# A change to a kernel

A Trainium2 kernel in Tile for eight cores. Each change is traced through the code before it is run; then its result is given, and at the end why.

## The inputs

From the reference program:

~~~python
kernel_name = 'mk_adaln_ffn_d1_seqx_r4_4272a4'
~~~

The reference program's inputs, by name, type and shape, before any split over the cores:

~~~text
x: bfloat16 [128, 64, 1024]
cond_128: bfloat16 [128, 128]
L0_cond_W0: bfloat16 [128, 128]
L0_cond_b0: bfloat16 [128]
L0_cond_W1: bfloat16 [128, 128]
L0_cond_b1: bfloat16 [128]
L0_cond_W2: bfloat16 [128, 8]
L0_cond_b2: bfloat16 [8]
L0_cond_weight: bfloat16 [8, 64, 64, 1]
L0_cond_bias_k: bfloat16 [8, 64]
L0_ffn_router_weight: bfloat16 [64, 1024]
L0_ffn_router_bias: bfloat16 [64]
L0_ffn_expert_bias: bfloat16 [64, 1024]
~~~

## The kernel

This version passes the check below.

~~~python
from concourse import bass, mybir
from concourse.libnrt import PhysicalAddress, get_dma_mask_from_physical, logical_to_physical_core_id
BF16 = mybir.dt.bfloat16
F32 = mybir.dt.float32
AF = mybir.ActivationFunctionType
OP = mybir.AluOpType
X = mybir.AxisListType.X
R = 8
T = 8
def input_shard_spec():
    ax = ("core_a", "core_b", "hbm")
    return {"x": (ax, None, None), "cond_128": (ax, None)}
def kernel(tc, ins, outs):
    nc = tc.nc
    PE, DVE, ACT, POOL, SP = nc.tensor, nc.vector, nc.scalar, nc.gpsimd, nc.sync
    out = outs[0]
    xr = ins["x"][:, :, :].rearrange("(t b) i h -> t (b i) h", b=2)
    outr = out[:, :, :].rearrange("(r t b) i h -> r t (b i) h", r=R, b=2)
    from contextlib import ExitStack
    with ExitStack() as es:
        cp = es.enter_context(tc.sbuf_pool(name="cp", bufs=1))
        wk = es.enter_context(tc.sbuf_pool(name="wk", bufs=2))
        ps_t = es.enter_context(tc.psum_pool(name="ps_t", bufs=2))
        ps_s = es.enter_context(tc.psum_pool(name="ps_s", bufs=4))
        ps_o = es.enter_context(tc.psum_pool(name="ps_o", bufs=2))
        first2 = cp.tile([128, 2, 1024], BF16, name="first2")
        recvt = [[cp.tile([128, 1024], BF16, name=f"recv{t}_{i}") for i in range(0 if t else 2, R - 1)] for t in range(T)]
        recv = [[r[:] for r in rr] for rr in recvt]
        recv[0] = [first2[:, 0], first2[:, 1]] + recv[0]
        xt = [cp.tile([128, 1024], BF16, name=f"xt{t}") for t in range(T)]
        ot = [cp.tile([128, 1024], BF16, name=f"ot{t}") for t in range(T)]
        cond = cp.tile([16, 128], BF16, name="cond")
        W0 = cp.tile([128, 128], BF16, name="W0")
        W1 = cp.tile([128, 128], BF16, name="W1")
        W2 = cp.tile([128, 8], BF16, name="W2")
        b0 = cp.tile([1, 128], BF16, name="b0")
        b1 = cp.tile([1, 128], BF16, name="b1")
        b2 = cp.tile([1, 8], BF16, name="b2")
        WK = cp.tile([128, 4, 64], BF16, name="WK")
        bk = cp.tile([8, 64], BF16, name="bk")
        rs9 = cp.tile([9, 64], BF16, name="rs9")
        brow0 = cp.tile([9, 2, 64], BF16, name="brow0")
        brows = cp.tile([9, T - 1, 2, 64], BF16, name="brows")
        Rn = cp.tile([128, 512], BF16, name="Rn")
        EB = cp.tile([65, 1024], BF16, name="EB")
        ident = cp.tile([128, 128], BF16, name="ident")
        later = cp.tile([1, 1024], BF16, name="later")
        delta = cp.tile([128, 16], BF16, name="delta")
        onesm = cp.tile([128, 128], BF16, name="onesm")
        ATbd = cp.tile([128, T, 2, 16, 4], BF16, name="ATbd")
        row = lambda ap: ap.rearrange("(z p) -> z p", z=1)
        ET = mybir.EngineType
        def sm(shape, dt=F32):
            return ps_s.tile(shape, dt, name="sm", tag="sm")
        def wt(shape, name, dt=F32):
            return wk.tile(shape, dt, name=name, tag=name)
        def x_half(t, g):
            pT = ps_t.tile([128, 4, 128], BF16, name="pT", tag="pT")
            for c in range(4):
                PE.transpose(pT[:, c, :], xt[t][:, (4 * g + c) * 128:(4 * g + c + 1) * 128], ident[:])
            return pT
        def x_router(xT, lo, hi, pX):
            for c in range(lo, hi):
                PE.matmul(pX[:], xT[:, c, :], RT[:, c % 4, :, c // 4], start=(c == 0), stop=(c == 7))
        halves = [(0, 512), (512, 1024)]
        cols0 = [(0, 288), (288, 576), (576, 800), (800, 1024)]
        first = cols0[2][0]
        def mix(t):
            pO = [ps_o.tile([128, 512], F32, name="pO", tag="pO") for _ in range(2)]
            if t == 0:
                pO += [sm([128, 512]) for _ in range(2)]
            for q, (lo, hi) in zip(pO, cols0 if t == 0 else halves):
                PE.matmul(q[:, 0:hi - lo], AT2(t), xt[t][:, lo:hi], start=True, stop=False)
            return pO
        def bias_row(t):
            pW = sm([65, 128])
            PE.matmul(
                pW[64:65, :], onesm[0:8, 0:1], (brows[0:8, t - 1] if t else brow0[0:8]).rearrange("p a o -> p (a o)"),
                start=True, stop=True)
            return pW
        def AT2(t):
            return ATbd[:, t].rearrange("p a o g -> p (a o g)")
        es.enter_context(tc.manual_schedule(engines={ET.PE, ET.DVE, ET.Activation, ET.SP, ET.Pool}))
        if True:
            POOL.dma_start(out=b0[:], in_=row(ins["L0_cond_b0"][:]))
            POOL.dma_start(out=b1[:], in_=row(ins["L0_cond_b1"][:]))
            DVE.memset(onesm[:], 1.0)
            DVE.memset(ident[:], 1.0)
            POOL.affine_select(ident[:], ident[:], [[-1, 128]], OP.is_equal, 0.0, base=0, channel_multiplier=1)
            POOL.dma_start(out=b2[:], in_=row(ins["L0_cond_b2"][:]))
            POOL.dma_start(out=bk[:], in_=ins["L0_cond_bias_k"][:, :])
            POOL.dma_start(out=rs9[8:9, :], in_=row(ins["L0_ffn_router_bias"][:]))
            POOL.memset(EB[64:65, :], 1.0)
            nc.scalar.preload_act_table(AF.Gelu)
            SP.dma_start(out=cond[:], in_=ins["cond_128"][:, :])
            SP.dma_start(out=W0[:], in_=ins["L0_cond_W0"][:, :])
            SP.dma_start(out=W1[:], in_=ins["L0_cond_W1"][:, :])
            SP.dma_start(out=Rn[:], in_=ins["L0_ffn_router_weight"][:, :].rearrange("e (g j) -> (e g) j", g=2))
            SP.dma_start(out=W2[:], in_=ins["L0_cond_W2"][:, :])
            for h in range(2):
                SP.dma_start(out=xt[0][:, 512 * h:512 * h + 512], in_=xr[0][:, 512 * h:512 * h + 512])
            SP.dma_start(
                out=WK[:], in_=ins["L0_cond_weight"][:, :, :, :].rearrange("k (o g) i z -> (k o) g (i z)", g=4))
            SP.dma_start(out=xt[1][:], in_=xr[1])
            SP.dma_start(out=EB[0:64, :], in_=ins["L0_ffn_expert_bias"][:, :])
            for t in range(2, T):
                SP.dma_start(out=xt[t][:], in_=xr[t])
            DVE.memset(ATbd[:], 0.0)
            DVE.memset(brow0[:], 1.0)
            DVE.memset(brows[:], 1.0)
            DVE.tensor_reduce(delta[:], ident[:].rearrange("p (k o) -> p o k", k=8), X, OP.max)
            pair = cp.tile([128, 64], BF16, name="pair")
            DVE.tensor_reduce(pair[:], ident[:].rearrange("p (e g) -> p e g", g=2), X, OP.max)
            pc = sm([128, 16], BF16)
            PE.transpose(pc[:], cond[:], ident[0:16, 0:16])
            condT = cp.tile([128, 16], BF16, name="condT")
            DVE.tensor_copy(condT[:], pc[:])
            p1 = sm([128, 16])
            PE.matmul(p1[:], b0[:], onesm[0:1, 0:16], start=True, stop=False)
            PE.matmul(p1[:], W0[:], condT[:], start=False, stop=True)
            h1 = cp.tile([128, 16], BF16, name="h1")
            ACT.activation(h1[:], p1[:], AF.Gelu)
            p2 = sm([128, 16])
            PE.matmul(p2[:], W1[:], h1[:], start=True, stop=False)
            PE.matmul(p2[:], b1[:], onesm[0:1, 0:16], start=False, stop=True)
            h2 = cp.tile([128, 16], BF16, name="h2")
            ACT.activation(h2[:], p2[:], AF.Gelu)
            nc.scalar.preload_act_table(AF.Exp)
            RT = cp.tile([128, 4, 64, 2], BF16, name="RT")
            pR = sm([128, 4, 64, 2], BF16)
            for c in range(4):
                PE.transpose(pR[:, c].rearrange("p e g -> p (e g)"), Rn[:, c * 128:(c + 1) * 128], ident[:])
            rsh = cp.tile([128, 1], F32, name="rsh")
            DVE.tensor_reduce(rsh[:], Rn[:], X, OP.add)
            rshb = cp.tile([128, 1], BF16, name="rshb")
            DVE.tensor_copy(rshb[:], rsh[:])
            p3 = sm([16, 8])
            PE.matmul(p3[:], h2[:], W2[:], start=True, stop=False)
            PE.matmul(p3[:], onesm[0:1, 0:16], b2[:], start=False, stop=True)
            DVE.tensor_copy(RT[:], pR[:])
            am = cp.tile([16, 1], F32, name="am")
            DVE.tensor_reduce(am[:], p3[:], X, OP.max, negate=True)
            ae = cp.tile([16, 8], F32, name="ae")
            asum = cp.tile([16, 1], F32, name="asum")
            ACT.activation(ae[:], p3[:], AF.Exp, bias=am[:, 0:1], accum_out=asum[:])
            xT = wt([128, 8, 128], "xT", BF16)
            pq = [pool.tile([128, 2, 128], BF16, name=n, tag=n) for pool, n in ((ps_t, "pT"), (ps_o, "pO")) for _ in range(2)]
            for c in range(8):
                PE.transpose(pq[c // 2][:, c % 2], xt[0][:, c * 128:(c + 1) * 128], ident[:])
            DVE.tensor_copy(xT[:, 0:2], pq[0][:])
            ACT.copy(xT[:, 2:4], pq[1][:])
            ACT.copy(xT[:, 4:6], pq[2][:])
            ar = cp.tile([16, 1], F32, name="ar")
            DVE.reciprocal(ar[:], asum[:])
            attr = cp.tile([16, 8, 16], BF16, name="attr")
            DVE.tensor_scalar(attr[:], ae[:].unsqueeze(2).to_broadcast([16, 8, 16]), ar[:, 0:1], None, OP.mult)
            DVE.tensor_copy(xT[:, 6:8], pq[3][:])
            pSK = ps_t.tile([8, 80], F32, name="pT", tag="pT")
            pS, pK = pSK[:, 0:64], pSK[:, 64:80]
            PE.matmul(pS, rshb[:].to_broadcast([128, 8]), pair[:], start=True, stop=True)
            pX = ps_t.tile([128, 64], F32, name="pT", tag="pT")
            x_router(xT, 0, 4, pX)
            pB = sm([128, 16])
            PE.matmul(pB[:], attr[:].rearrange("p k o -> p (k o)"), ident[0:16, 0:16], start=True, stop=True)
            ACT.copy(rs9[0:8, :], pS)
            PE.matmul(pK, attr[:, :, 0], ident[0:16, 0:16], start=True, stop=True)
            attD = cp.tile([128, 2, T, 16], BF16, name="attD")
            def spread(lo, hi):
                DVE.tensor_tensor(
                    attD[:, :, lo:hi], delta[:].unsqueeze(1).unsqueeze(1).to_broadcast([128, 2, hi - lo, 16]),
                    pB[:].rearrange("p (t a) -> p a t", a=2)[:, :, lo:hi].unsqueeze(3).to_broadcast(
                        [128, 2, hi - lo, 16]), OP.mult)
            def experts(lo, hi):
                pA = {a: sm([128, 4, hi - lo, 16]) for a in (0, 1)}
                for a in pA:
                    for g in range(4):
                        PE.matmul(
                            pA[a][64 * a:64 * a + 64, g], WK[:, g], attD[:, a, lo:hi], start=True, stop=True)
                return pA
            def experts_out(pA, lo, hi, ev):
                for a in pA:
                    h = slice(64 * a, 64 * a + 64)
                    ev[a](ATbd[h, lo:hi, a], pA[a][h].rearrange("p g t o -> p t o g"))
            spread(0, 1)
            x_router(xT, 4, 8, pX)
            pA = experts(0, 1)
            DVE.tensor_tensor(
                brow0[0:8], pK[:, 0:2].unsqueeze(2).to_broadcast([8, 2, 64]),
                bk[:].unsqueeze(1).to_broadcast([8, 2, 64]), OP.mult)
            attK = cp.tile([8, T, 2], BF16, name="attK")
            ACT.copy(attK[:], pK.rearrange("p (t a) -> p t a", a=2))
            spread(1, T)
            xR = wt([128, 64], "xR", BF16)
            ACT.copy(xR[:], pX[:])
            experts_out(pA, 0, 1, (ACT.copy, DVE.tensor_copy))
            pL = sm([128, 64])
            pL2 = ps_t.tile([128, 64], F32, name="pT", tag="pT")
            for q in (pL, pL2):
                PE.matmul(q[:], brow0[:].rearrange("p a o -> p (a o)"), rs9[:], start=True, stop=False)
            pW = bias_row(0)
            for q in (pL, pL2):
                PE.matmul(q[:], AT2(0), xR[:], start=False, stop=True)
            POOL.tensor_tensor(
                brows[0:8], attK[:, 1:T].unsqueeze(3).to_broadcast([8, T - 1, 2, 64]),
                bk[:].unsqueeze(1).unsqueeze(1).to_broadcast([8, T - 1, 2, 64]), OP.mult)
            for t in range(T):
                nxt = t + 1 < T
                if t == 0:
                    pT = x_half(1, 0)
                pO = mix(t)
                if t:
                    pW = bias_row(t)
                if t == 0:
                    L, L2 = pL, pL2
                else:
                    L = L2 = wt([128, 64], "L")
                    DVE.tensor_copy(L[:], pL[:])
                nm = wt([128, 1], "nm")
                DVE.tensor_reduce(nm[:], L[:], X, OP.max, negate=True)
                m8 = wt([128, 8], "m8")
                DVE.max(m8[:], L[:])
                p8 = wt([128, 8], "p8")
                s8 = wt([128, 1], "s8")
                ACT.activation(p8[:], m8[:], AF.Exp, bias=nm[:, 0:1], accum_out=s8[:])
                p = wt([128, 64], "p")
                ACT.activation(p[:], L2[:], AF.Exp, bias=nm[:, 0:1])
                if nxt:
                    xT = wt([128, 8, 128], "xT", BF16)
                    if t:
                        pT = x_half(t + 1, 0)
                    ACT.copy(xT[:, 0:4], pT[:])
                    if t:
                        pT = x_half(t + 1, 1)
                        ACT.copy(xT[:, 4:8], pT[:])
                lr = wt([128, 64], "lr")
                DVE.match_replace(lr[:], m8[:], L[:], -3.0e38)
                msk = wt([128, 64], "msk")
                DVE.tensor_tensor(msk[:], L[:], lr[:], OP.not_equal)
                r8 = wt([128, 1], "r8")
                DVE.reciprocal(r8[:], s8[:])
                wq = wt([128, 64], "wq", BF16)
                DVE.scalar_tensor_tensor(wq[:], p[:], r8[:, 0:1], msk[:], OP.mult, OP.mult)
                s = wt([128, 1], "s")
                DVE.tensor_reduce(s[:], p[:], X, OP.add)
                rs = wt([128, 1], "rs")
                DVE.reciprocal(rs[:], s[:])
                PE.matmul(pW[0:64, :], wq[:], ident[:], start=True, stop=True)
                wT = wt([65, 128], "wT", BF16)
                DVE.tensor_copy(wT[:], pW[:])
                ws = wt([128, 1], "ws")
                DVE.tensor_tensor(ws[:], s8[:], rs[:], OP.mult)
                if t == 0:
                    pT = x_half(1, 1)
                    ACT.copy(xT[:, 4:8], pT[:])
                    ys = []
                    for q in (0, 2, 1, 3):
                        lo, hi = cols0[q]
                        pq = pO[q][:, 0:hi - lo]
                        PE.matmul(pq, wT[:], EB[:, lo:hi], start=False, stop=True)
                        if q < 2:
                            DVE.scalar_tensor_tensor(
                                ot[t][:, lo:hi], pq, ws[:, 0:1], xt[t][:, lo:hi], OP.mult, OP.add)
                        else:
                            y = wt([128, hi - lo], f"y{q}", BF16)
                            ys.append(y)
                            ACT.activation(y[:], pq, AF.Copy, scale=ws[:, 0:1])
                    for y, (lo, hi) in zip(ys, cols0[2:]):
                        DVE.tensor_tensor(ot[t][:, lo:hi], y[:], xt[t][:, lo:hi], OP.add)
                else:
                    for h in range(2):
                        sl = slice(512 * h, 512 * h + 512)
                        PE.matmul(pO[h][:], wT[:], EB[:, sl], start=False, stop=True)
                        DVE.scalar_tensor_tensor(
                            ot[t][:, sl], pO[h][:], ws[:, 0:1], xt[t][:, sl], OP.mult, OP.add)
                if t == 0:
                    pA = experts(1, 3)
                    experts_out(pA, 1, 3, (ACT.copy, ACT.copy))
                if nxt:
                    pX = sm([128, 64])
                    x_router(xT, 0, 8, pX)
                    xR = wt([128, 64], "xR", BF16)
                    ACT.copy(xR[:], pX[:])
                    pL = sm([128, 64])
                    PE.matmul(pL[:], brows[:, t].rearrange("p a o -> p (a o)"), rs9[:], start=True, stop=False)
                    PE.matmul(pL[:], AT2(t + 1), xR[:], start=False, stop=True)
                if t == 1:
                    pA = experts(3, T)
                    experts_out(pA, 3, T, (ACT.copy, ACT.copy))
        whole = [(0, 1024)]
        def sent(t, i):
            if t == 0 and i < 3:
                return [cols0[0], cols0[1], (first, 1024)]
            if t == 0 and i == 3:
                return [(0, first), (first, 1024)]
            if 0 < t < 3 and i < 5:
                return halves
            return whole
        def groups(*senders):
            return [(g, whole[0]) for g in senders]
        shared = [
            [([0, 1], c) for c in cols0[:2] + [(first, 1024)]] + groups([2], [3], [4], [5], [6]),
            groups([0], [1], [2, 3], [4], [5, 6]),
            groups([0, 1], [2, 3], [4], [5, 6]),
            groups([0, 1, 2], [3, 4], [5, 6]),
            groups([0, 1, 2, 3], [4, 5, 6]),
            groups([0, 1, 2, 3], [4, 5, 6]),
            groups([0, 1, 2, 3, 4, 5, 6]),
            groups([0, 1, 2, 3, 4, 5, 6]),
        ]
        base = [sum(len(g) for g in shared[:t]) for t in range(T)]
        n_sems = sum(len(g) for g in shared)
        with tc.collective(
            replica_groups=[list(range(R))], shared_outs=[first2[:]] + [r[:] for rr in recvt for r in rr], sems=n_sems,
        ) as cc:
            for arm in tc.SwitchCoreId([mybir.EngineType.Pool, mybir.EngineType.SP], n=256):
                lg = arm.logical
                rank = lg % R
                par = arm.node_id_4 & 1
                root = PhysicalAddress.from_phys(logical_to_physical_core_id(lg - rank, par, trn_type="TRN2"))
                def mask_of(r):
                    src = logical_to_physical_core_id(lg - rank + r, par, trn_type="TRN2")
                    return get_dma_mask_from_physical(src, root.phys)
                near = [r for r in range(1, R) if mask_of(r) == 0xFFFF]
                far = [r for r in range(1, R) if r not in near]
                order = near[:2] + far[:3] + near[2:] + far[3:]
                if rank == 0:
                    cc.wait_entry_barrier(synchronizes=[])
                    def own(t, cols):
                        for lo, hi in cols:
                            SP.dma_start(out=outr[0, t][:, lo:hi], in_=ot[t][:, lo:hi])
                    own(0, [(0, first), (first, 1024)])
                    n0, n1 = near[:2]
                    for t in range(T):
                        if t > 2:
                            own(t, whole)
                        for k, (grp, (lo, hi)) in enumerate(shared[t]):
                            if t < 2 and k == len(shared[t]) - 1:
                                own(t + 1, halves[:1])
                            pair01 = t == 0 and grp == [0, 1]
                            cc.wait_inc(
                                cc.sems[base[t] + k],
                                sum(bin(mask_of(order[i])).count("1") for i in grp for u, v in sent(t, i)
                                    if lo <= u and v <= hi),
                                acquire=[first2[:, :, lo:hi]] if pair01 else [recv[t][i][:, lo:hi] for i in grp])
                            if pair01:
                                SP.dma_start(
                                    out=outr[n0:n1 + 1:n1 - n0, 0, :, lo:hi].rearrange("r p h -> p r h"),
                                    in_=first2[:, :, lo:hi])
                                continue
                            for i in grp:
                                SP.dma_start(out=outr[order[i], t][:, lo:hi], in_=recv[t][i][:, lo:hi])
                        if t < 2:
                            own(t + 1, halves[1:])
                else:
                    i = order.index(rank)
                    for t in range(T):
                        if t < 2 and i >= 5:
                            POOL.tensor_copy(later[:], ot[t][0:1, :])
                        for u, v in sent(t, i):
                            (k,) = [k for k, (grp, (lo, hi)) in enumerate(shared[t]) if i in grp and lo <= u and v <= hi]
                            cc.remote_dma(
                                recv[t][i][:, u:v], ot[t][:, u:v],
                                remote_sem=cc.sems[base[t] + k],
                                pid=root.pnc, routing_id=root.rid, dma_engine_mask=mask_of(rank),
                            )
~~~

## The check

Each version is built for the chip and then run in the instruction-level simulator with its race detector on. The run must end, and the outputs must be finite and agree with the reference within bounds. A version can fail by a data race, a semaphore race, a deadlock, NaN or inf, wrong values, a read of memory that it has not written, or a refusal by the build. The simulator fills memory that was never written with NaN and refuses most reads of bytes that still belong to an earlier tile. Tile gives a tile its slot at its first write; tiles of one tag take their slots in the order in which the code first writes them, while other ready work may be reordered; a deadlock over slots is found when the kernel is built.

## Change 1, to the kernel above

~~~diff
--- before.py
+++ after.py
@@ -363,3 +363,6 @@
                                 remote_sem=cc.sems[base[t] + k],
                                 pid=root.pnc, routing_id=root.rid, dma_engine_mask=mask_of(rank),
                             )
+        for t in range(T):
+            for grp, (lo, hi) in shared[t]:
+                DVE.memset(recv[t][grp[0]][0:1, lo:lo + 1], 0.0)
~~~

### Trace

1. The diff has one hunk. After the `with tc.collective(...)` block, at the indentation of that `with` and inside the `ExitStack`, a loop over t and `shared[t]` issues `DVE.memset(recv[t][grp[0]][0:1, lo:lo+1], 0.0)`. It touches partition 0, one bf16 column, of the receive buffers (`first2`, `recvt`). No PSUM, pool tag, allocation or named semaphore changes.

2. Indices. `recv[0]` is two views of `first2` plus i=2..6, seven entries. `recvt[1]` to `recvt[7]` have seven each. The largest `grp[0]` is 6, at t=0. The groups number 8,5,4,3,2,2,1,1, so 26 memsets. At t=0 the first three go to `recv[0][0]` at columns 0, 288 and 576; the rest use column 0. At t=7 there is one, on `recv[7][0]`. All are in bounds, and no two name the same element.

3. Operand legality. Each is an SBUF write by VectorE, shape [1,1], starting at partition 0. Byte offsets within a row are 0, 576 and 1152, multiples of 2, which meets the element alignment the Trainium skill's SBUF page asks for. A memset has no tensor input, so neither the two-quadrant hazard nor an unwritten read arises.

4. Do `recv`, `shared`, `lo` and `hi` hold the right objects afterwards? `recv` and `shared` are not rebound in the arms. `t`, `grp`, `lo` and `hi` are set afresh by the new loops. The tiles sit in `cp`, bufs=1, each under its own name, and `es` is still open, so no bytes have passed to another tile.

5. Rank 0: can a peer's remote write land after the memset? Take the first trip, `pair01` with columns (0,288). The sum counts one piece from each of senders 0 and 1. `near` means mask 0xFFFF, 16 bits each, so the wait is for 32, if `order[0]` and `order[1]` are near, which the passing code's `n0, n1 = near[:2]` already needs. The memset byte, column 0 of sender 0, is inside that piece. The third trip covers (576,1024), and the memset at 576 is inside it.

6. Middle trip: t=1, group [2,3]. Both senders have i<5 and send `halves`, so the sum runs over four pieces, all with the same semaphore `base[1]+2`. Last trip: t=7, group 0..6, one whole piece each. In every group the wait value equals every increment its senders can give, so passing it means all data has landed; the DMA page of the Trainium skill says only the full count means that. No remote write into the 26 bytes is outstanding once SP has passed the waits.

7. Rank 0: is the memset ordered after the local reads? SP issues `SP.dma_start(out=outr[order[i], t][:, lo:hi], in_=recv[t][i][:, lo:hi])` and, for the pair, a read of `first2[:, :, lo:hi]`. Those DMAs only start on the queue; completion is later. DVE is not among the switch's engines and could run ahead if nothing held it. A value of 0 written early would reach `out`, or the detector would report a race.

8. What closes that is dependency tracking. `in_=recv[t][i]` is an ordinary tile access, and the memset writes the same tile, a write-after-read. Tile records accesses per tile and emits the semaphore for DMA completion. `manual_schedule` appears to fix issue order; the kernel has no hand-written waits for its ordinary work, such as DVE writing `ot` and SP in the arm reading it, so semaphores are still generated under it. The same tracking applies from arm to following code. The code that joins the arms is not printed, so this rests on the general rule.

9. The chain is then: remote write, semaphore, SP wait with `acquire=[recv...]`, SP DMA read, its completion, DVE memset. Every link is ordered.

10. Ranks 1 to 7. `cc.remote_dma(recv[t][i]...)` names the local handle, but the bytes land on `root`. Local `recv` receives nothing from anyone, so the local memset collides with nothing. If the handle is counted as a local write, the memset merely waits for the send.

11. Deadlock? DVE's memsets are the last DVE work. `ot` and everything the arms need is issued earlier on DVE, so no arm waits on a memset.

12. Values: nothing reads `recv` after the memsets, so outputs stay as before.

13. Weighing up: the riskiest access is the memset of `recv[t][grp[0]]` on rank 0 against SP's output DMAs. It is closed by the tracked read `in_=recv[t][i][:, lo:hi]`, and for the peers by the full-count `cc.wait_inc`. A data race through an untracked switch exit remains the main alternative. The forecast is that the version passes.

Verdict before the run: it passes the check (chance of passing: 69 in 100).

### Result

The version passed the check.

## Why change 1 passed

A near version read memory that it had not written, or went out of bounds:

~~~text
concourse.bass_interp.WorkerFailure: Worker process crashed during simulation: 5 (exit code 1), 6 (exit code 1)
Worker 5 raised RuntimeError: Attempt to read data for sbuf tensor first2_109 (id: 6) accessed memory that's uninitialized
(The other workers' errors are in this exception's `raised`, and on stderr.)
~~~

From that version to this one:

~~~diff
--- before.py
+++ after.py
@@ -364,6 +364,5 @@
                                 pid=root.pnc, routing_id=root.rid, dma_engine_mask=mask_of(rank),
                             )
-        seen = cp.tile([1, n_sems], BF16, name="seen")
         for t in range(T):
-            for k, (grp, (lo, hi)) in enumerate(shared[t]):
-                DVE.tensor_copy(seen[:, base[t] + k:base[t] + k + 1], recv[t][grp[-1]][0:1, lo:lo + 1])
+            for grp, (lo, hi) in shared[t]:
+                DVE.memset(recv[t][grp[0]][0:1, lo:lo + 1], 0.0)
~~~

Two places could have broken. On rank 0 each memset rewrites one bf16 element that a peer's remote write fills and an SP DMA then reads. That element lies in the slice passed as `acquire=[first2[:, :, lo:hi]] if pair01 else [recv[t][i][:, lo:hi] for i in grp]`. Later reads and writes of acquired buffers wait for the announced count, and after the arms join they wait for the largest count over the arms. The join pads the arms that announced less, so a sender's memset is not held for a count that the sender never receives. The read `in_=recv[t][i][:, lo:hi]` (or the `first2` one) must also finish first; Tile tracks that write-after-read.

On the other seven ranks nobody writes `first2` or `recvt`: `cc.remote_dma` puts the bytes on `root`. `DVE.memset(recv[t][grp[0]][0:1, lo:lo + 1], 0.0)` only writes, so empty bytes do no harm.

The near version differs there: `DVE.tensor_copy(seen[...], recv[t][grp[-1]][0:1, lo:lo + 1])` runs on every core and reads those bytes. Its message names worker 5 and `first2_109` as uninitialized, which fits the first trip's `recv[0][1]`. Workers 5 and 6 both crashed and only one core has rank 0, so at least one of them is a sender.

On a chip. No chip run of this version is shown, and a pass in the simulator leaves that open.

The trace in hindsight. Step 3 decided it, with "nor an unwritten read arises", joined to step 10's "Local `recv` receives nothing from anyone". Step 6 is false in "once SP has passed the waits": `cc.wait_inc` by default executes nothing and holds no engine; the acquired slice makes the later accesses wait. Step 9's link "SP wait with `acquire=[recv...]`" errs in the same way; the DMA read and the memset themselves depend on the count. Steps 5 and 6 speak of bytes where each memset writes one bf16 element of two bytes, so the 26 memsets write 52 bytes, not 26. Step 8 leaves the switch exit to a general rule, because the joining code is not printed; for the counts, the rule that a dependent after the join waits for the largest count over the arms supports it, and the pass agrees. Step 11 does not ask whether a sender's memset could wait for a count that never comes; the padding at the join answers that. The counts recount correctly: 26 groups, 32 for the first wait, four pieces at t=1 for group [2,3].

To carry over. When code after a per-core switch touches a buffer that only one core receives into, check every core: a read there needs bytes written locally on the senders too, while a write needs no such bytes, but should lie inside the slices named in `acquire=`, with the full count announced, and follow the local reads of those bytes, which Tile tracks.
